# A change to a kernel

A Trainium2 kernel in Tile for eight cores. Each change is traced through the code before it is run; then its result is given, and at the end why.

## The inputs

From the reference program:

~~~python
kernel_name = 'mk_flamingo_gated_d1_seqx_r8_4635b0'
~~~

The reference program's inputs, by name, type and shape, before any split over the cores:

~~~text
x: bfloat16 [4, 256, 128]
ctx_1024: bfloat16 [4, 256, 128]
g_xattn: bfloat16 [1]
g_ffn: bfloat16 [1]
L0_xattn_igate_w: bfloat16 [8, 384]
L0_xattn_igate_b: bfloat16 [8]
L0_xattn_fgate_w: bfloat16 [8, 384]
L0_xattn_fgate_b: bfloat16 [8]
L0_xattn_ln_scale: bfloat16 [128]
L0_ffn_switch_w: bfloat16 [128, 8]
L0_ffn_switch_b: bfloat16 [8]
L0_ffn_w1: bfloat16 [8, 128, 512]
L0_ffn_b1: bfloat16 [8, 512]
L0_ffn_w2: bfloat16 [8, 512, 128]
L0_ffn_b2: bfloat16 [8, 128]
~~~

## The kernel

This version passes the check below.

~~~python
import numpy as np
import ml_dtypes
from concourse import bass, mybir
AF = mybir.ActivationFunctionType
ALU = mybir.AluOpType
AX = mybir.AxisListType
ET = mybir.EngineType
BF = mybir.dt.bfloat16
FH = mybir.dt.float16
F32 = mybir.dt.float32
P = 128
NH = 8
DH = 16
NEG = -1e30
OFF = -float(2.0 ** 99)
QS = 16.0
GRP = [list(range(8))]
def input_shard_spec():
    return {
        "x": (("core_a", "core_b"), None, None),
        "ctx_1024": (("core_a", "core_b"), None, None),
    }
def _const_a():
    i = np.arange(P)
    cols = [
        np.where(i[:, None] <= i[None, :], 0.0, NEG),
        np.repeat((i[:, None] // DH == np.arange(NH)[None, :]) * (0.25 / QS), DH + 1, axis=1),
        ((i[:, None] // DH) % 4 == np.arange(4)[None, :]) * (0.25 / QS),
        np.repeat(np.arange(8)[None, :], P, 0),
    ]
    return np.concatenate(cols, axis=1).astype(ml_dtypes.bfloat16)
def kernel(tc, ins, outs):
    nc = tc.nc
    out = outs[0]
    blob_a = nc.inline_tensor(_const_a(), name="blob_a")
    V, S, G, T = nc.vector, nc.scalar, nc.gpsimd, nc.tensor
    order = tc.manual_schedule(engines={ET.PE, ET.DVE, ET.Activation, ET.Pool, ET.SP})
    with tc.sbuf_pool(name="sb", bufs=1) as sb, tc.psum_pool(name="pa", bufs=1) as pa, order:
        def t(shape, dt, name):
            return sb.tile(shape, dt, name=name)
        X2 = t([P, 2, P], BF, "X2")
        C2 = t([P, 2, P], BF, "C2")
        Xo = t([P, P], BF, "Xo")
        Co = t([P, P], BF, "Co")
        FBr = t([P, 1], F32, "FBr")
        CA = t([P, blob_a.shape[1]], BF, "CA")
        W = t([16, 3, P], BF, "W")
        w1 = t([P, 8, 512], BF, "w1")
        w2 = t([P, 8, 4, P], BF, "w2")
        LNS = t([P, P], BF, "LNS")
        GG = t([P, 2], BF, "GG")
        sw = t([P, 8], BF, "sw")
        gbp = t([P, 16], BF, "gbp")
        swp = t([P, 8], BF, "swp")
        b1 = t([P, 512], BF, "b1")
        b2 = t([P, 8, P], BF, "b2")
        Ib = t([P, P], BF, "Ib")
        Ih = t([P, P], FH, "Ih")
        Iq = t([P, P], FH, "Iq")
        If = t([P, P], F32, "If")
        Uf = t([P, P], F32, "Uf")
        Lf = t([P, P], F32, "Lf")
        zb = t([P, 512], BF, "zb")
        zf = t([P, P], F32, "zf")
        onf = t([P, P], F32, "onf")
        nof = t([P, P], F32, "nof")
        on = t([P, P], BF, "on")
        FBt = t([P, 2], F32, "FBt")
        gP = t([P, 8], F32, "gP")
        pI = t([40, 8], BF, "pI")
        nI = t([40, 8], BF, "nI")
        pH = t([40, P], BF, "pH")
        nH = t([40, P], BF, "nH")
        MT = CA[:, 0:128]
        BD = CA[:, 128:264]
        HM = CA[:, 264:268]
        iota = CA[:, 268:276]
        Ahl = t([40, P], BF, "Ahl")
        Mb = t([40, P], BF, "Mb")
        AEb = t([40, 1], BF, "AEb")
        dA = t([40, 8], BF, "dA")
        vO = t([P, 8, DH + 1], FH, "vO")
        vP1 = t([P, 8, DH + 1], BF, "vP1")
        vP = t([P, 8, DH + 1], FH, "vP")
        chalf = t([P, 2], F32, "chalf")
        S.preload_act_table(AF.Softplus)
        nc.sync.dma_start(out=X2[:], in_=ins["x"][0].rearrange("(j p) d -> p j d", p=P))
        G.dma_start(out=W[0:8], in_=ins["L0_xattn_igate_w"].rearrange("h (a d) -> h a d", a=3))
        nc.sync.dma_start(out=C2[:], in_=ins["ctx_1024"][0].rearrange("(j p) d -> p j d", p=P))
        nc.sync.dma_start(out=W[8:16], in_=ins["L0_xattn_fgate_w"].rearrange("h (a d) -> h a d", a=3))
        V.memset(zb[:], 0.0)
        V.memset(gbp[:], 0.0)
        V.memset(zf[:], 0.0)
        V.memset(onf[:], 1.0)
        V.memset(nof[:], -1.0)
        V.memset(on[:], 1.0)
        V.memset(chalf[:], -0.5)
        V.memset(b1[:], 0.0)
        V.memzero(b2[:])
        V.memset(FBt[:, 0:1], OFF)
        V.memset(FBt[:, 1:2], 0.0)
        rV = V.snap(V.partition_id() % 2)
        G.affine_select(out=Ib[:], in_=zb[:, 0:P], pattern=[[-1, P]], compare_op=ALU.not_equal, fill=1.0,
                        base=0, channel_multiplier=1)
        nc.sync.dma_start(out=gbp[0:1, 0:8], in_=ins["L0_xattn_igate_b"][:].unsqueeze(0))
        nc.sync.dma_start(out=gbp[0:1, 8:16], in_=ins["L0_xattn_fgate_b"][:].unsqueeze(0))
        nc.sync.dma_start(out=CA[:], in_=blob_a[:, :])
        G.affine_select(out=If[:], in_=zf[:], pattern=[[-1, P]], compare_op=ALU.not_equal, fill=1.0,
                        base=0, channel_multiplier=1)
        G.affine_select(out=Lf[:], in_=nof[:], pattern=[[-1, P]], compare_op=ALU.is_gt, fill=0.0,
                        base=0, channel_multiplier=1)
        G.affine_select(out=Uf[:], in_=onf[:], pattern=[[1, P]], compare_op=ALU.is_ge, fill=0.0,
                        base=0, channel_multiplier=-1)
        nc.sync.dma_start(out=GG[:, 0:1], in_=ins["g_xattn"][:].unsqueeze(0).to_broadcast([P, 1]))
        nc.sync.dma_start(out=GG[:, 1:2], in_=ins["g_ffn"][:].unsqueeze(0).to_broadcast([P, 1]))
        nc.sync.dma_start(out=LNS[:], in_=ins["L0_xattn_ln_scale"][:].unsqueeze(0).to_broadcast([P, P]))
        V.tensor_scalar(Iq[:], Ib[:], QS, None, op0=ALU.mult)
        V.tensor_copy(out=FBr[:], in_=FBt[:, bass.ds(rV, 1)])
        V.memset(swp[:], 0.0)
        V.memset(Mb[:], 0.0)
        V.memset(Ahl[:], 0.0)
        V.memset(pI[:], 0.0)
        V.memset(AEb[:], 0.0)
        V.memset(dA[:], 0.0)
        V.memset(vO[:, :, DH:DH + 1], 1.0)
        V.memset(vP1[:, :, DH:DH + 1], 1.0)
        nc.sync.dma_start(out=w1[:], in_=ins["L0_ffn_w1"].rearrange("e d f -> d e f"))
        nc.sync.dma_start(out=b2[0:1], in_=ins["L0_ffn_b2"][:].unsqueeze(0))
        nc.sync.dma_start(out=b1[0:8], in_=ins["L0_ffn_b1"][:, :])
        nc.sync.dma_start(out=sw[:], in_=ins["L0_ffn_switch_w"][:, :])
        nc.sync.dma_start(out=swp[0:1], in_=ins["L0_ffn_switch_b"][:].unsqueeze(0))
        nc.sync.dma_start(out=w2[:], in_=ins["L0_ffn_w2"].rearrange("e (p c) d -> p e c d", c=4))
        trash = pa.tile([P, 512], F32, name="trash", tag="b7")
        def fill(n, w=512):
            for _ in range(n):
                T.matmul(trash[:, 0:w], zb[:, 0:P], zb[:, 0:w], start=True, stop=True)
        fill(4)
        st = t([P, 2, 6], F32, "st")
        mv = t([P, 2, 2], F32, "mv")
        rs = t([P, 2], F32, "rs")
        trx = pa.tile([P, 2, P], BF, name="trx", tag="b0")
        trc = pa.tile([P, 2, P], BF, name="trc", tag="b1")
        xT = t([P, 2, P], BF, "xT")
        cT = t([P, 2, P], BF, "cT")
        nm = t([16, 1], F32, "nm")
        junk = t([16, P], F32, "junk")
        Wc = t([16, P], BF, "Wc")
        wt = pa.tile([P, 2, 16], F32, name="wt", tag="b2")
        wT = t([P, 2, 16], BF, "wT")
        gq = pa.tile([P, 2, 16], F32, name="gq", tag="b3")
        gc = pa.tile([P, 2, 16], F32, name="gc", tag="b4")
        gcs = t([P, 2, 16], F32, "gcs")
        g = t([P, 2, 16], F32, "g")
        ve = t([P, 2], F32, "ve")
        Xs = [X2[:, 0], Xo[:]]
        Cs = [C2[:, 0], Co[:]]
        V.tensor_copy(out=Xo[:].unsqueeze(1), in_=X2[:, bass.ds(rV, 1), :])
        for j in range(2):
            T.transpose(trx[:, j], Xs[j], Ib[:])
        fill(1, 256)
        for j in range(2):
            V.bn_stats(st[:, j], Xs[j])
        V.tensor_copy(out=Co[:].unsqueeze(1), in_=C2[:, bass.ds(rV, 1), :])
        for j in range(2):
            V.bn_aggr(mv[:, j], st[:, j])
        V.tensor_scalar(ve[:], mv[:, :, 1], 1e-5, None, op0=ALU.add)
        G.tensor_tensor(rs[:], ve[:], chalf[:], op=ALU.pow)
        V.tensor_copy(out=xT[:], in_=trx[:])
        S.activation(junk[:], W[:, 0], AF.Identity, scale=-1.0 / P, accum_out=nm[:])
        for j in range(2):
            T.transpose(trc[:, j], Cs[j], Ib[:])
        V.tensor_copy(out=cT[:], in_=trc[:])
        T.matmul(wt[:, 1], W[:, 1], Ib[0:16, 0:16], start=True, stop=False)
        T.matmul(wt[:, 1], W[:, 2], Ib[0:16, 0:16], start=False, stop=True)
        T.matmul(wt[:, 0], W[:, 0], Ib[0:16, 0:16], start=True, stop=False)
        T.matmul(wt[:, 0], nm[:].to_broadcast([16, P]), If[0:16, 0:16], start=False, stop=True)
        S.copy(wT[:], wt[:])
        fill(1, 128)
        for j in range(2):
            T.matmul(gc[:, j], on[:], gbp[:], start=True, stop=False)
            T.matmul(gc[:, j], cT[:, j], wT[:, 1], start=False, stop=True)
        for j in range(2):
            T.matmul(gq[:, j], xT[:, j], wT[:, 0], start=True, stop=True)
        V.tensor_copy(out=gcs[:], in_=gc[:])
        for j in range(2):
            V.scalar_tensor_tensor(g[:, j], gq[:, j], rs[:, j:j + 1], gcs[:, j], op0=ALU.mult, op1=ALU.add)
        sp = t([P, 2, 8], F32, "sp")
        S.activation(sp[:], g[:, :, 8:16], AF.Softplus, scale=-1.0)
        S.preload_act_table_set("natural_log_exp_and_others")
        V.tensor_scalar(gP[:], g[:, 0, 0:8], FBr[:], None, op0=ALU.add)
        xn = t([P, P], FH, "xn")
        V.tensor_scalar(xn[:], Xo[:], mv[:, 1, 0:1], rs[:, 1:2], op0=ALU.subtract, op1=ALU.mult)
        V.tensor_copy(out=pI[0:8], in_=Ib[0:8, 0:8])
        V.tensor_copy(out=pI[32:40], in_=Ib[32:40, 32:40])
        V.tensor_scalar(nI[:], Ib[0:40, 0:8], -1.0, None, op0=ALU.mult)
        V.tensor_copy(out=pH[:].rearrange("p (h d) -> p h d", h=8), in_=pI[:].unsqueeze(2).to_broadcast([40, 8, DH]))
        V.tensor_copy(out=Ih[:], in_=Ib[:])
        V.tensor_scalar(nH[:], pH[:], -1.0, None, op0=ALU.mult)
        kM = t([P, 4, P], FH, "kM")
        G.tensor_tensor(kM[:], cT[:, 1].unsqueeze(1).to_broadcast([P, 4, P]),
                        HM.unsqueeze(2).to_broadcast([P, 4, P]), op=ALU.mult)
        G.tensor_copy(out=vO[:, :, 0:DH], in_=Co[:].rearrange("p (h d) -> p h d", h=8))
        G.tensor_copy(out=vP1[:, :, 0:DH], in_=C2[:, 0].rearrange("p (h d) -> p h d", h=8))
        aP = pa.tile([8, P], F32, name="aP", tag="b2")
        aO = pa.tile([8, P], F32, name="aO", tag="b1")
        lds = [pa.tile([P, 4, P], F32, name=f"ld{hh}", tag=f"b{5 + hh}") for hh in range(2)]
        for hh in range(2):
            T.matmul(lds[hh][:], Ib[:], MT.unsqueeze(1).to_broadcast([P, 4, P]), start=True, stop=False)
        fill(1, 256)
        T.matmul(aO[:], g[:, 1, 0:8], If[:], start=True, stop=False)
        T.matmul(aP[:], gP[:], If[:], start=True, stop=False)
        trq = pa.tile([P, P], F32, name="trq", tag="b0")
        T.matmul(trq[:], xn[:], Iq[:], start=True, stop=True)
        T.matmul(aP[:], sp[:, 0], Lf[:], start=False, stop=True)
        T.matmul(aO[:], sp[:, 1], Uf[:], start=False, stop=True)
        qT = t([P, P], FH, "qT")
        AP_ = t([8, 1], F32, "AP_")
        V.tensor_copy(out=qT[:], in_=trq[:])
        V.reduce_max(out=AP_[:], in_=aP[:], axis=AX.X)
        V.tensor_tensor_scan(Mb[0:8], zf[0:8], aO[:], AP_[:], op0=ALU.add, op1=ALU.max)
        G.tensor_scalar(dA[0:8], nI[0:8], AP_[:], 0.0, op0=ALU.mult, op1=ALU.add)
        G.tensor_copy(out=AEb[0:8], in_=AP_[:])
        V.tensor_copy(out=Ahl[0:8], in_=aO[:])
        V.tensor_tensor(Ahl[32:40], aO[:], Ahl[0:8], op=ALU.subtract)
        qkp = [pa.tile([P, 4, P], F32, name=f"qk{hh}", tag=f"b{3 + hh}") for hh in range(2)]
        eP = pa.tile([P, 8], F32, name="eP", tag="b0")
        wz = pa.tile([P, P + 8], F32, name="wz", tag="b2")
        for m in range(4):
            for hh in range(2):
                ps = slice(64 * hh, 64 * hh + 64)
                T.matmul(qkp[hh][:, m], kM[ps, m], qT[ps, :], start=True, stop=True)
        T.matmul(eP[:], Lf[:], sp[:, 0], start=True, stop=False)
        T.matmul(eP[:], If[:], gP[:], start=False, stop=False)
        T.matmul(wz[:, P:P + 8], Uf[:], sp[:, 1], start=True, stop=False)
        T.matmul(eP[:], on[0:40, :], dA[:], start=False, stop=True)
        for hh in range(2):
            for h in range(4):
                k = hh * 4 + h
                T.matmul(lds[hh][:, h], nI[:, k:k + 1].to_broadcast([40, P]), Mb[:], start=False, stop=False)
        T.matmul(wz[:, 0:P], nH[:], Mb[:], start=False, stop=False)
        T.matmul(wz[:, 0:P], pH[:], AEb[:].to_broadcast([40, P]), start=False, stop=False)
        T.matmul(wz[:, P:P + 8], Mb[:], nI[:], start=False, stop=True)
        for hh in range(2):
            T.matmul(lds[hh][:].rearrange("p h d -> p (h d)"), Ahl[:],
                     pI[:, hh * 4:hh * 4 + 4].unsqueeze(2).to_broadcast([40, 4, P]), start=False, stop=True)
        e2 = t([P, 2], F32, "e2")
        e3 = t([P, 2], F32, "e3")
        e4 = t([P, 2], F32, "e4")
        S.activation(e2[:], GG[:], AF.Exp, scale=2.0)
        G.tensor_scalar(e3[:], e2[:], 1.0, 0.0, op0=ALU.add, op1=ALU.add)
        ew = t([P, 8], F32, "ew")
        ez = t([P, P + 8], F32, "ez")
        Eb = t([P, 8, P], FH, "Eb")
        Cb = t([P, 8, P], FH, "Cb")
        qks = t([P, 8, P], FH, "qks")
        S.copy(qks[:, 0:4], qkp[0][:])
        S.activation(ew[:], eP[:], AF.Exp)
        S.activation(ez[:], wz[:], AF.Exp)
        for q in range(4):
            S.activation(Eb[:, 2 * q:2 * q + 2], lds[q // 2][:, (q % 2) * 2:(q % 2) * 2 + 2], AF.Exp)
        V.tensor_copy(out=qks[:, 4:8], in_=qkp[1][:])
        V.reciprocal(e4[:], e3[:])
        num = pa.tile([P, 8, DH + 1], F32, name="num", tag="b1")
        stp = pa.tile([P, 136], F32, name="stp", tag="b0")
        stb = t([P, 136], FH, "stb")
        qTw = t([P, P], FH, "qTw")
        em = t([P, 8], F32, "em")
        G.tensor_tensor(vP[:], vP1[:], ew[:].unsqueeze(2).to_broadcast([P, 8, DH + 1]), op=ALU.mult)
        G.tensor_scalar(em[:], ez[:, P:P + 8], 1e-6, 0.0, op0=ALU.add, op1=ALU.add)
        T.matmul(stp[:], C2[:, 0], vP[:].rearrange("p h d -> p (h d)"), start=True, stop=True)
        V.tensor_tensor(qTw[:], qT[:], ez[:, 0:P], op=ALU.mult)
        V.tensor_tensor(stb[:], stp[:], BD, op=ALU.mult)
        T.matmul(num[:].rearrange("p h d -> p (h d)"), qTw[:], stb[:], start=True, stop=False)
        for q in range(4):
            hs = slice(2 * q, 2 * q + 2)
            V.tensor_tensor(Cb[:, hs], Eb[:, hs], qks[:, hs], op=ALU.mult)
            for h in range(2 * q, 2 * q + 2):
                T.matmul(num[:, h], Cb[:, h], vO[:, h], start=False, stop=(h == 7))
        th = t([P, 2], F32, "th")
        gs = t([P, P], F32, "gs")
        dx = t([P, 8], F32, "dx")
        dn = t([P, 8], F32, "dn")
        rn = t([P, 8], F32, "rn")
        hb = t([P, 8, DH], F32, "hb")
        hf = hb[:].rearrange("p h d -> p (h d)")
        den = num[:, :, DH]
        G.tensor_scalar(th[:], e4[:], -2.0, 1.0, op0=ALU.mult, op1=ALU.add)
        G.tensor_scalar(gs[:], LNS[:], th[:, 0:1], 0.0, op0=ALU.mult, op1=ALU.add)
        V.scalar_tensor_tensor(dx[:], den, 1e-6, em[:], op0=ALU.add, op1=ALU.max)
        V.scalar_tensor_tensor(dn[:], den, 1e-6, dx[:], op0=ALU.subtract, op1=ALU.max, reverse0=True)
        V.reciprocal(rn[:], dn[:])
        V.tensor_tensor(hb[:], num[:, :, 0:DH], rn[:].unsqueeze(2).to_broadcast([P, 8, DH]), op=ALU.mult)
        def stats(src, n):
            s6 = t([P, 6], F32, f"s6{n}")
            m2 = t([P, 2], F32, f"m2{n}")
            lv = t([P, 1], F32, f"lv{n}")
            rr = t([P, 1], F32, f"rr{n}")
            V.bn_stats(s6[:], src)
            V.bn_aggr(m2[:], s6[:])
            S.activation(lv[:], m2[:, 1:2], AF.Ln, bias=1e-5)
            S.activation(rr[:], lv[:], AF.Exp, scale=-0.5)
            return m2, rr
        m2, rr = stats(hf, "h")
        hg = t([P, P], F32, "hg")
        x2 = t([P, P], F32, "x2")
        V.scalar_tensor_tensor(hg[:], hf, m2[:, 0:1], gs[:], op0=ALU.subtract, op1=ALU.mult)
        V.scalar_tensor_tensor(x2[:], hg[:], rr[:], Xo[:], op0=ALU.mult, op1=ALU.add)
        m3, r3 = stats(x2[:], "x")
        S.preload_act_table(AF.Gelu_apprx_tanh)
        tf = t([P, P], FH, "tf")
        V.tensor_scalar(tf[:], x2[:], m3[:, 0:1], r3[:], op0=ALU.subtract, op1=ALU.mult)
        trash2 = pa.tile([P, 512], F32, name="trash2", tag="b1")
        def fill2(n, w=512):
            for _ in range(n):
                T.matmul(trash2[:, 0:w], zb[:, 0:P], zb[:, 0:w], start=True, stop=True)
        hps = {}
        def bias1(e):
            hps[e] = pa.tile([P, 4, P], F32, name=f"hp{e}", tag=f"b{(3, 4, 5, 6, 7, 0)[e % 6]}")
            for c in range(4):
                T.matmul(hps[e][:, c], b1[:, c::4], Ib[:, e:e + 1].to_broadcast([P, P]), start=(c == 0),
                         stop=False)
        for e in range(6):
            bias1(e)
        fill2(5)
        trt = pa.tile([P, P], FH, name="trt", tag="b2")
        T.transpose(trt[:], tf[:], Ih[:])
        tT = t([P, P], FH, "tT")
        V.tensor_copy(out=tT[:], in_=trt[:])
        lg = pa.tile([P, 8], F32, name="lg", tag="b2")
        mx8 = t([P, 8], F32, "mx8")
        ix8 = t([P, 8], mybir.dt.uint32, "ix8")
        ixf = t([P, 1], F32, "ixf")
        oh = t([P, 8], F32, "oh")
        dl = t([P, 8], F32, "dl")
        el = t([P, 8], F32, "el")
        se = t([P, 1], F32, "se")
        s1 = t([P, 1], F32, "s1")
        tnh = t([P, 8], F32, "tnh")
        dm = t([P, 8], F32, "dm")
        rd = t([P, 8], F32, "rd")
        cf = t([P, 8], F32, "cf")
        lgs = t([P, 8], F32, "lgs")
        ob = t([P, P], BF, "ob")
        ges = {}
        def w1_bank(e):
            for c in range(4):
                T.matmul(hps[e][:, c], w1[:, e, c::4], tT[:], start=False, stop=(c == 3))
            ge = sb.tile([P, 4, P], BF, name=f"ge{e}", tag="ge", bufs=6)
            ges[e] = ge
            S.activation(ge[:], hps[e][:], AF.Gelu_apprx_tanh)
        def w2_bank(e):
            y = pa.tile([P, P], F32, name=f"y{e}", tag=f"b{(1, 2, 5, 6, 7, 0, 1, 2)[e]}")
            ys[e] = y
            T.matmul(y[:], on[:], b2[:, e], start=True, stop=False)
            for c in range(4):
                T.matmul(y[:], ges[e][:, c], w2[:, e, c], start=False, stop=(c == 3))
        state = {}
        def pick(e):
            a = ob if e == 7 else t([P, P], F32, f"acc{e}")
            V.scalar_tensor_tensor(a[:], ys[e][:], cf[:, e:e + 1], state["acc"][:], op0=ALU.mult, op1=ALU.add)
            state["acc"] = a
        ys = {}
        state["acc"] = x2
        w1_bank(0)
        T.matmul(lg[:], tT[:], sw[:], start=True, stop=False)
        T.matmul(lg[:], on[:], swp[:], start=False, stop=True)
        w1_bank(1)
        w1_bank(2)
        V.tensor_copy(out=lgs[:], in_=lg[:])
        V.max(out=mx8[:], in_=lgs[:])
        V.tensor_scalar(dl[:], lgs[:], mx8[:, 0:1], 0.5, op0=ALU.subtract, op1=ALU.mult)
        V.max_index(out=ix8[:], in_max=mx8[:], in_values=lgs[:])
        S.activation(tnh[:], dl[:], AF.Tanh)
        V.tensor_copy(out=ixf[:], in_=ix8[:, 0:1])
        V.tensor_scalar(oh[:], iota, ixf[:], th[:, 1:2], op0=ALU.is_equal, op1=ALU.mult)
        V.tensor_scalar(dm[:], tnh[:], -1.0, 1.0, op0=ALU.mult, op1=ALU.add)
        V.reciprocal(rd[:], dm[:])
        V.scalar_tensor_tensor(el[:], tnh[:], 1.0, rd[:], op0=ALU.add, op1=ALU.mult)
        V.reduce_sum(out=se[:], in_=el[:], axis=AX.X)
        V.reciprocal(s1[:], se[:])
        V.tensor_scalar(cf[:], oh[:], s1[:], None, op0=ALU.mult)
        w1_bank(3)
        w2_bank(0)
        w1_bank(4)
        bias1(6)
        w2_bank(1)
        w1_bank(5)
        bias1(7)
        w2_bank(2)
        w1_bank(6)
        w2_bank(3)
        w1_bank(7)
        for e in range(8):
            if e > 3:
                w2_bank(e)
            pick(e)
        every = t([P, 8, P], BF, "every")
        with tc.collective(replica_groups=GRP, shared_outs=[every[:]], sems=1) as cc:
            (recv,) = cc.sems
            cc.remote_dma_broadcast_einops(every[:], ob[:], remote_sem=recv, repeat="R p f -> S p R f")
            cc.wait_inc(recv, 16, acquire=[every[:]])
        nc.sync.dma_start(out=out[:, :, :].rearrange("b (h p) d -> p (b h) d", p=P), in_=every[:])
~~~

## The check

Each version is built for the chip and then run in the instruction-level simulator with its race detector on. The run must end, and the outputs must be finite and agree with the reference within bounds. A version can fail by a data race, a semaphore race, a deadlock, NaN or inf, wrong values, a read of memory that it has not written, or a refusal by the build. The simulator fills memory that was never written with NaN and refuses most reads of bytes that still belong to an earlier tile. Tile gives a tile its slot at its first write; tiles of one tag take their slots in the order in which the code first writes them, while other ready work may be reordered; a deadlock over slots is found when the kernel is built.

## Change 1, to the kernel above

~~~diff
--- before.py
+++ after.py
@@ -99,7 +99,6 @@
         V.memzero(b2[:])
         V.memset(FBt[:, 0:1], OFF)
         V.memset(FBt[:, 1:2], 0.0)
-        rV = V.snap(V.partition_id() % 2)
         G.affine_select(out=Ib[:], in_=zb[:, 0:P], pattern=[[-1, P]], compare_op=ALU.not_equal, fill=1.0,
                         base=0, channel_multiplier=1)
         nc.sync.dma_start(out=gbp[0:1, 0:8], in_=ins["L0_xattn_igate_b"][:].unsqueeze(0))
@@ -111,11 +110,11 @@
                         base=0, channel_multiplier=1)
         G.affine_select(out=Uf[:], in_=onf[:], pattern=[[1, P]], compare_op=ALU.is_ge, fill=0.0,
                         base=0, channel_multiplier=-1)
+        rG = G.snap(G.partition_id() % 2)
+        G.tensor_copy(out=FBr[:], in_=FBt[:, bass.ds(rG, 1)])
         nc.sync.dma_start(out=GG[:, 0:1], in_=ins["g_xattn"][:].unsqueeze(0).to_broadcast([P, 1]))
         nc.sync.dma_start(out=GG[:, 1:2], in_=ins["g_ffn"][:].unsqueeze(0).to_broadcast([P, 1]))
         nc.sync.dma_start(out=LNS[:], in_=ins["L0_xattn_ln_scale"][:].unsqueeze(0).to_broadcast([P, P]))
-        V.tensor_scalar(Iq[:], Ib[:], QS, None, op0=ALU.mult)
-        V.tensor_copy(out=FBr[:], in_=FBt[:, bass.ds(rV, 1)])
         V.memset(swp[:], 0.0)
         V.memset(Mb[:], 0.0)
         V.memset(Ahl[:], 0.0)
@@ -142,46 +141,46 @@
         trc = pa.tile([P, 2, P], BF, name="trc", tag="b1")
         xT = t([P, 2, P], BF, "xT")
         cT = t([P, 2, P], BF, "cT")
-        nm = t([16, 1], F32, "nm")
+        nm = t([16, 1], BF, "nm")
         junk = t([16, P], F32, "junk")
-        Wc = t([16, P], BF, "Wc")
         wt = pa.tile([P, 2, 16], F32, name="wt", tag="b2")
         wT = t([P, 2, 16], BF, "wT")
         gq = pa.tile([P, 2, 16], F32, name="gq", tag="b3")
         gc = pa.tile([P, 2, 16], F32, name="gc", tag="b4")
-        gcs = t([P, 2, 16], F32, "gcs")
         g = t([P, 2, 16], F32, "g")
         ve = t([P, 2], F32, "ve")
         Xs = [X2[:, 0], Xo[:]]
         Cs = [C2[:, 0], Co[:]]
-        V.tensor_copy(out=Xo[:].unsqueeze(1), in_=X2[:, bass.ds(rV, 1), :])
-        for j in range(2):
-            T.transpose(trx[:, j], Xs[j], Ib[:])
+        G.tensor_copy(out=Xo[:].unsqueeze(1), in_=X2[:, bass.ds(rG, 1), :])
+        G.tensor_copy(out=Co[:].unsqueeze(1), in_=C2[:, bass.ds(rG, 1), :])
+        with nc.allow_low_precision("the row mean only feeds a bf16 weight"):
+            S.activation(junk[:], W[:, 0], AF.Identity, scale=-1.0 / P, accum_out=nm[:])
+        T.transpose(trx[:, 0], Xs[0], Ib[:])
         fill(1, 256)
+        T.transpose(trx[:, 1], Xs[1], Ib[:])
+        T.transpose(trc[:, 0], Cs[0], Ib[:])
+        T.matmul(wt[:, 1], W[:, 1], Ib[0:16, 0:16], start=True, stop=False)
+        T.matmul(wt[:, 1], W[:, 2], Ib[0:16, 0:16], start=False, stop=True)
+        T.matmul(wt[:, 0], W[:, 0], Ib[0:16, 0:16], start=True, stop=False)
+        T.matmul(wt[:, 0], nm[:].to_broadcast([16, P]), Ib[0:16, 0:16], start=False, stop=True)
+        T.transpose(trc[:, 1], Cs[1], Ib[:])
+        fill(1, 384)
         for j in range(2):
             V.bn_stats(st[:, j], Xs[j])
-        V.tensor_copy(out=Co[:].unsqueeze(1), in_=C2[:, bass.ds(rV, 1), :])
-        for j in range(2):
             V.bn_aggr(mv[:, j], st[:, j])
         V.tensor_scalar(ve[:], mv[:, :, 1], 1e-5, None, op0=ALU.add)
         G.tensor_tensor(rs[:], ve[:], chalf[:], op=ALU.pow)
-        V.tensor_copy(out=xT[:], in_=trx[:])
-        S.activation(junk[:], W[:, 0], AF.Identity, scale=-1.0 / P, accum_out=nm[:])
-        for j in range(2):
-            T.transpose(trc[:, j], Cs[j], Ib[:])
+        S.copy(xT[:], trx[:])
+        S.copy(wT[:], wt[:])
         V.tensor_copy(out=cT[:], in_=trc[:])
-        T.matmul(wt[:, 1], W[:, 1], Ib[0:16, 0:16], start=True, stop=False)
-        T.matmul(wt[:, 1], W[:, 2], Ib[0:16, 0:16], start=False, stop=True)
-        T.matmul(wt[:, 0], W[:, 0], Ib[0:16, 0:16], start=True, stop=False)
-        T.matmul(wt[:, 0], nm[:].to_broadcast([16, P]), If[0:16, 0:16], start=False, stop=True)
-        S.copy(wT[:], wt[:])
-        fill(1, 128)
         for j in range(2):
             T.matmul(gc[:, j], on[:], gbp[:], start=True, stop=False)
             T.matmul(gc[:, j], cT[:, j], wT[:, 1], start=False, stop=True)
         for j in range(2):
             T.matmul(gq[:, j], xT[:, j], wT[:, 0], start=True, stop=True)
-        V.tensor_copy(out=gcs[:], in_=gc[:])
+        V.tensor_scalar(Iq[:], Ib[:], QS, None, op0=ALU.mult)
+        gcs = t([P, 2, 16], F32, "gcs")
+        S.copy(gcs[:], gc[:])
         for j in range(2):
             V.scalar_tensor_tensor(g[:, j], gq[:, j], rs[:, j:j + 1], gcs[:, j], op0=ALU.mult, op1=ALU.add)
         sp = t([P, 2, 8], F32, "sp")
@@ -357,20 +356,27 @@
         state = {}
         def pick(e):
             a = ob if e == 7 else t([P, P], F32, f"acc{e}")
-            V.scalar_tensor_tensor(a[:], ys[e][:], cf[:, e:e + 1], state["acc"][:], op0=ALU.mult, op1=ALU.add)
-            state["acc"] = a
+            if e == 1:
+                V.tensor_scalar(a[:], ys[e][:], cf[:, e:e + 1], None, op0=ALU.mult)
+            else:
+                V.scalar_tensor_tensor(a[:], ys[e][:], cf[:, e:e + 1], state[e % 2][:], op0=ALU.mult, op1=ALU.add)
+            state[e % 2] = a
+            if e == 6:
+                a = t([P, P], F32, "accs")
+                V.tensor_tensor(a[:], state[0][:], state[1][:], op=ALU.add)
+                state[1] = a
         ys = {}
-        state["acc"] = x2
+        state[0] = x2
         w1_bank(0)
         T.matmul(lg[:], tT[:], sw[:], start=True, stop=False)
         T.matmul(lg[:], on[:], swp[:], start=False, stop=True)
         w1_bank(1)
-        w1_bank(2)
         V.tensor_copy(out=lgs[:], in_=lg[:])
         V.max(out=mx8[:], in_=lgs[:])
         V.tensor_scalar(dl[:], lgs[:], mx8[:, 0:1], 0.5, op0=ALU.subtract, op1=ALU.mult)
         V.max_index(out=ix8[:], in_max=mx8[:], in_values=lgs[:])
         S.activation(tnh[:], dl[:], AF.Tanh)
+        w1_bank(2)
         V.tensor_copy(out=ixf[:], in_=ix8[:, 0:1])
         V.tensor_scalar(oh[:], iota, ixf[:], th[:, 1:2], op0=ALU.is_equal, op1=ALU.mult)
         V.tensor_scalar(dm[:], tnh[:], -1.0, 1.0, op0=ALU.mult, op1=ALU.add)
~~~

### Trace

1. The hunks in diff order.
 - Setup: `rV` on the vector queue is dropped. `rG` is made on Pool after the `Uf` select, and Pool now writes `FBr`. The early `Iq` write is removed.
 - Tiles: `nm` changes from F32 to BF, `Wc` [16,128] is removed, and `gcs` is allocated later.
 - Front end: `Xo` and `Co` are written by Pool with `bass.ds(rG, 1)`. `junk`/`nm` move to the front under `allow_low_precision`. The PE order of `trx` (b0), `trc` (b1), `wt` (b2) and the fills (b7) changes. The mean matmul takes `Ib` instead of `If`.
 - Evacuation: `xT` and `gcs` move to the scalar engine, and `Iq` is written just before `gcs`.
 - Tail: `pick` keeps two chains, `state[0]` and `state[1]`, with a new tile `accs`. `w1_bank(2)` moves behind the `tnh` activation.

2. Names. Does any use of `rV` survive? Its three uses were `FBr`, `Xo` and `Co`, and each now reads `rG`. `Wc` has no other use in the printed code. `state["acc"]` was used only in `pick` and its initial assignment, and both are replaced. No undefined name is left.

3. Pool's dynamic reads. `G.tensor_copy(out=FBr[:], in_=FBt[:, bass.ds(rG, 1)])` reads [128,1] of a [128,2] tile with rG 0 or 1. Both columns are written by the two `V.memset(FBt...)` lines above. `X2[:, bass.ds(rG, 1), :]` is [128,1,128] of [128,2,128], and `Xo[:].unsqueeze(1)` has the same shape. `C2` is alike. The DMAs fill all of X2 and C2. All operands are in SBUF, so the ban on Pool touching PSUM, which the Trainium skill states, is not met. The register comes from Pool's own `snap`, so its value is held on the engine that uses it. The odd/even selection is unchanged: FBt column 0 is OFF and column 1 is 0.

4. Could Pool's eight cores read stale bytes between these instructions? The Trainium skill warns of partitions written by another core in the preceding Pool instruction. FBr, Xo and Co are written partition by partition from V-written or DMA-written sources, and none of the three reads another's output. `pow` reads `ve` and `chalf`, both from V. Later, `G.tensor_copy(out=vO..., in_=Co[...])` keeps the same partitions, hence the same core. Consumers on other engines get Tile's semaphores from the tracked tile accesses.

5. `nm` in bf16. The activation reads `W[:, 0]`, 16 rows by 128, filled by the two W DMAs, and accumulates into [16,1]. Is a bf16 accumulator output refused? The call sits inside `nc.allow_low_precision(...)`, which is the opt-out for such a check. The destination is SBUF, so the 4-byte PSUM write rule does not apply. The Trainium skill says the accumulator sums fp32 results, so only the final value is rounded.

6. Value effect of that rounding. The result is -mean of a W row, with relative error about 2^-9. `wt[:, 0]` becomes W plus nm and is then rounded to bf16 in `wT` anyway, with an error of the same relative size on each larger weight. The extra term is that small error times the sum of x over 128 features, a fraction of the existing rounding unless the x rows carry a large mean. This is not a visible shift.

7. Operands of the mean matmul. `nm[:].to_broadcast([16, P])` is bf16 [16,128] with step 0; `Ib[0:16, 0:16]` is bf16 [16,16]. Both now share a dtype, K=16, and the output is [128,16]. out[p,c] = sum over k of nm[k]·I[k,c] = nm[c], as needed. Is step 0 legal for a stationary bf16 operand? The weight-load range quoted by the Trainium skill is -1023 to 1024 elements, and 0 lies in it. This closes.

8. Accumulation bits. In b2, `wt[:, 1]` runs start then stop, then `wt[:, 0]` runs start then stop. The second start clears the bank's bits but not its data, and column group 1 is complete by then. In b0, `trx[:, 0]`, a fill to b7, then `trx[:, 1]`: transposes overwrite only their own columns, each 128 bf16 wide, even and contiguous. In b1, `trc[:, 0]` and `trc[:, 1]` have the wt matmuls between them, but in another bank. Nothing accumulates across these.

9. Queue order under `manual_schedule`; is there a cycle?
 - Pool: selects, FBr, Xo, Co, pow. Only pow waits on V's `ve`.
 - V: bn_stats 0, bn_aggr 0, bn_stats 1 (waits for Xo), bn_aggr 1, ve, cT (waits for trc), Iq, g.
 - ACT: nm, xT (trx), wT (wt), gcs (gc), sp.
 - PE: trx 0, fill, trx 1 (Xo), trc 0, wt (nm), trc 1 (Co), fill, gc (cT, wT), gq (xT), lds and later.
 V's `cT` waits on PE's trc 1, which needs Pool's Co, which is ahead of pow. ACT's `gcs` needs gc, which needs cT and wT, both earlier in their own queues. V's g needs gcs, rs and gq. Every wait points to earlier work.

10. Slots. trx, trc, wt, gq and gc hold b0 to b4 and are first written by PE ahead of their successors. `aP` (b2) follows wT's read, `aO` (b1) follows cT's read, `trq` (b0) follows xT's read. `qkp` takes b3 and b4 after g and gcs. PE reaches each successor only after its predecessor's readers can run without PE: aO needs g[:,1], which already follows all of them. No slot cycle forms.

11. Bank sharing between engines. ACT reads trx and wt in b0 and b2 while V reads trc in b1 and PE writes b7 or b4. `S.copy(gcs)` reads b4 while V reads gq in b3 later. Both gc groups are written before gcs starts, since gcs depends on the tile. Any same-bank pair is the same tile or a successor, which Tile orders.

12. Moved `Iq`. It is read by `T.matmul(trq[:], xn[:], Iq[:]...)`, well after. V writes it ahead of g, and `Ib` comes from Pool early. The write precedes the read, and its tile name is unchanged.

13. `pick` by hand. e=0: acc0 = y0·cf0 + x2, state[0]=acc0. e=1: acc1 = y1·cf1, state[1]=acc1. e=2: acc2 uses acc0. e=3: acc3 uses acc1. e=4, 5: the same. e=6: acc6 uses acc4, then accs = acc6 + acc5, state[1]=accs. e=7: ob = y7·cf7 + accs. Each expert is counted once and x2 once. The only PSUM tensor input per instruction is `ys`, within the one-PSUM-input rule; the `accs` inputs are both SBUF tiles starting at partition 0, so V's quadrant hazard is absent.

14. Moved `w1_bank(2)`. ACT order is gelu 0, gelu 1, tanh, gelu 2. tanh needs `dl`, from lgs, from lg, whose PE matmuls precede bank 2. Bank 2's hps (b5) was biased earlier, and ge2 is still the third of six slots. w2_bank(0) and (1) come later. y2 (b5) still waits for gelu 2, issued well ahead. No new wait loop appears.

15. Weighing. No fault followed from any hunk. The riskiest new access is the bf16 accumulator `accum_out=nm[:]` feeding a bf16 broadcast matmul; the `allow_low_precision` line and the fp32 internal sum close it, and the numeric effect stays beneath wT's rounding. Pool's register-indexed copies come next and are closed by their SBUF operands and matching shapes. The forecast is a pass, with a small remainder for a builder check on the new accumulator dtype.

Verdict before the run: it passes the check (chance of passing: 86 in 100).

### Result

The version passed the check.

## Why change 1 passed

A near version read memory that it had not written, or went out of bounds:

~~~text
concourse.bass_interp.WorkerFailure: Worker process crashed during simulation: 1 (exit code 1), 2 (exit code 1), 3 (exit code 1), 4 (exit code 1), 5 (exit code 1), 6 (exit code 1), 8 (exit code 1)
Worker 1 raised RuntimeError: Attempt to read data for sbuf tensor nm_202 (id: 52) accessed memory that's uninitialized
(The other workers' errors are in this exception's `raised`, and on stderr.)
~~~

From that version to this one:

~~~diff
--- before.py
+++ after.py
@@ -154,4 +154,6 @@
         G.tensor_copy(out=Xo[:].unsqueeze(1), in_=X2[:, bass.ds(rG, 1), :])
         G.tensor_copy(out=Co[:].unsqueeze(1), in_=C2[:, bass.ds(rG, 1), :])
+        with nc.allow_low_precision("the row mean only feeds a bf16 weight"):
+            S.activation(junk[:], W[:, 0], AF.Identity, scale=-1.0 / P, accum_out=nm[:])
         T.transpose(trx[:, 0], Xs[0], Ib[:])
         fill(1, 256)
@@ -169,6 +171,4 @@
         V.tensor_scalar(ve[:], mv[:, :, 1], 1e-5, None, op0=ALU.add)
         G.tensor_tensor(rs[:], ve[:], chalf[:], op=ALU.pow)
-        with nc.allow_low_precision("the row mean only feeds a bf16 weight"):
-            S.activation(junk[:], W[:, 0], AF.Identity, scale=-1.0 / P, accum_out=nm[:])
         S.copy(xT[:], trx[:])
         S.copy(wT[:], wt[:])
~~~

The change makes `nm` a bf16 tile and moves its reader, `T.matmul(wt[:, 0], nm[:].to_broadcast([16, P]), Ib[0:16, 0:16], ...)`, ahead of the statistics block. The place that could most easily have broken is the order between that matmul and the one instruction that writes `nm`, `S.activation(junk[:], W[:, 0], AF.Identity, scale=-1.0 / P, accum_out=nm[:])`.

In this version the activation stands before the first `T.transpose`, so it is traced before the matmul. The matmul then has a write to depend on, and Tile makes the tensor engine wait for it.

In the near version the same activation stood after the `pow` line, which is behind the matmul in the code. When the matmul was traced, nothing had written `nm`, so there was no write for it to wait on. Its run says so: `Attempt to read data for sbuf tensor nm_202 (id: 52) accessed memory that's uninitialized`. `nm` is written nowhere else, and the two hunks do nothing but move that activation, so the cause is pinned.

The rule is that Tile takes a read's dependencies from the accesses recorded before it, so a write that comes later in the code cannot feed it. That is how Tile tracks accesses; the message shows its effect. In the original kernel the activation also stood before the matmul.

On a chip. No chip run of this version is shown, and a pass in the simulator leaves that open.

The trace in hindsight. The forecast was right. Step 7 rests on the wrong ground: the range it quotes is a condition for fast weight load, not a rule on which steps are legal. A better ground is that the original kernel already uses a bf16 stationary operand of step 0 in `nI[:, k:k + 1].to_broadcast([40, P])`.

Step 9 came nearest to deciding it: it lists `nm` first on ACT and "wt (nm)" as a wait on PE, and finds that every wait points to earlier work. Steps 5 to 7 treat the accumulator's dtype, rounding and broadcast, and step 15 calls that accumulator the riskiest new access. None says outright that the activation must precede the matmul in the code, which is the point the near version got wrong.

The result settles the doubt left in step 15 about a builder check on the bf16 accumulator: it was accepted under `allow_low_precision`. It also settles that the rounding in step 6 stayed within the bounds of the check.

To carry over. When a change moves a matmul forward past other work, find every instruction that writes each of its operands and check that it still comes earlier in the code, since Tile cannot make a read wait for a write traced after it.
